# A change to a kernel

A Trainium2 kernel in raw Bass. Each change is traced through the code before it is run; then its result is given, and at the end why.

## The inputs

From the reference program:

~~~python
kernel_name = 'mk_hybrid_d1_jaxref_r8_4f498b'
~~~

The reference program's inputs, by name, type and shape:

~~~text
L0_attn_a_residual: float32 [2, 1024, 128]
L0_attn_a_w_fc: float32 [128, 128]
L0_attn_a_w_proj: float32 [128, 128]
L0_attn_a_ln_g: float32 [128]
L0_attn_a_ln_b: float32 [128]
L0_attn_b_Wq: float32 [128, 128]
L0_attn_b_bq: float32 [128]
L0_attn_b_Wk: float32 [128, 128]
L0_attn_b_bk: float32 [128]
L0_attn_b_Wv: float32 [128, 128]
L0_attn_b_bv: float32 [128]
L0_attn_b_Wbeta: float32 [128, 16]
L0_attn_b_bbeta: float32 [16]
L0_attn_b_Wo: float32 [128, 128]
L0_attn_b_bo: float32 [128]
L0_ffn_W1: float32 [8, 128, 512]
L0_ffn_b1: float32 [8, 512]
L0_ffn_W2: float32 [8, 512, 128]
L0_ffn_b2: float32 [8, 128]
~~~

## The kernel

This version passes the check below. Parts that the changes do not touch are left out, as marked.

~~~python
from contextlib import ExitStack
import concourse.bass as bass
from concourse import mybir
ALU = mybir.AluOpType
ACT = mybir.ActivationFunctionType
F32 = mybir.dt.float32
AX_X = mybir.AxisListType.X
P = 128
C = 128
NB = 2
BLK = 8
QT_ = 4
NT = 2
NQ = NT * BLK // QT_
GB = P // NB
NE = 8
FF = 512
FC = FF // P
AH = 4
AD = C // AH
NM = 4
H = 16
D = C // H
R = 2 * D
PW = 3 * C + H
SEG = 16
EPS = 1e-5
ROUND = 2.0 ** 23
ROUND_S = 1.5 * 2.0 ** 23
Y_STAGES = ("bias2", "bias2ed", "project", "out", "outed")
def spread(own, other):
    s, other, n_other, filling = [], list(other), len(other), False
    for n, stage in enumerate(own):
        s.append(stage)
        filling = stage[0] in ("down", "mix") or filling and stage[0] not in ("weigh", "mixed")
        while n_other - len(other) < n_other * (n + 1) // len(own):
            if filling and other[0][0] in Y_STAGES:
                break
            s.append(other.pop(0))
    return s + other
def attend_in(q):
    return [("stats", "Y", q), ("norm", "Y", q), ("stats", "Z", q), ("norm", "Z", q)]
def attend(q):
    s = [("turn", "x", "Z", q)]
    for h in range(AH):
        s.append(("score", q, h))
        if h:
            s.append(("mix", q, h - 1))
    return s + [("mix", q, AH - 1), ("mixed", q)]
def route(f):
    return [("stats", "F", f), ("norm", "F", f), ("route", f)]
def routed(f):
    return [("turn", "x", "F", f), ("turn", "w", f), ("bias2", f), ("bias2ed", f)]
def experts(f, more, before=None, last=False):
    s = []
    for e in range(NE + last):
        own = []
        if e < NE:
            own += [("up", f, e, c) for c in range(FC)]
        down = (f, e - 1) if e else before
        if down:
            own += [("down", *down, i) for i in range(QT_)] + [("weigh", *down)]
        s += spread(own, more.get(e, []))
    return s
def project(q):
    return [("turn", "x", "D", q)] + [("project", q, i) for i in range(QT_)] + [("lengths", q)]
def transfers(t):
    return ([("turn", "P", t, n) for n in range(2)] + [("turn", "Q", t, n) for n in range(2)]
            + [("unfold", t, n) for n in range(2)] + [("add", t)])
def chain(t):
    return [("state", t, g) for g in range(GB if t == 0 else GB - 1)]
def read_out(t):
    s = [("turn", "S", t, n) for n in range(2)]
    if t == 0:
        s.append(("carry", 0))
    s += [("read", t, j) for j in range(BLK)]
    for n in range(2):
        s += [("turn", "O", t, n), ("out", t, n), ("outed", t, n)]
    return s
def plan():
    def block(t, *js):
        return [("block", t, j) for j in js]
    def norm_d(q):
        return [("stats", "D", q), ("norm", "D", q)]
    s = [("stats", "Y", 0), ("norm", "Y", 0), ("stats", "Z", 0), ("stats", "Y", 1), ("norm", "Z", 0),
         ("norm", "Y", 1), ("stats", "Z", 1)]
    s += attend(0)[:3] + [("norm", "Z", 1)] + attend(0)[3:]
    a1 = attend(1)
    s += a1[:2] + route(0)[:1] + a1[2:4] + route(0)[1:] + a1[4:] + route(1)[:1] + routed(0)
    s += experts(0, {0: route(1)[1:], 3: routed(1), 4: attend_in(2), 6: attend_in(3)})
    s += experts(1, {0: norm_d(0), 1: project(0) + [("turn", "x", "Z", 2)], 2: [("turn", "x", "Z", 3)], 3: [("keys", 0)] + block(0, 0), 5: block(0, 1),
                     7: block(0, 2)}, before=(0, NE - 1), last=True)
    s += norm_d(1) + attend(2)[1:3] + project(1) + attend(2)[3:]
    s += route(2)[:1] + block(0, 3) + [("keys", 1)] + route(2)[1:]
    s += spread(attend(3)[1:], block(0, 4, 5)) + routed(2) + route(3)
    s += experts(2, {0: block(0, 6), 2: block(0, 7), 3: routed(3), 4: transfers(0)})
    c0 = chain(0)
    s += experts(3, {0: c0[:8] + norm_d(2), 1: c0[8:16] + project(2), 2: c0[16:24] + [("keys", 2)], 3: c0[24:34] + block(1, 0), 4: c0[34:44], 5: c0[44:54] + block(1, 1), 6: c0[54:]},
                 before=(2, NE - 1), last=True)
    s += read_out(0)
    s += route(4) + norm_d(3) + routed(4) + project(3)
    s += experts(4, {0: block(1, 2) + [("keys", 3)], 2: block(1, 3), 4: block(1, 4), 5: route(5), 6: routed(5), 7: block(1, 5)})
    c1 = chain(1)
    s += experts(5, {0: block(1, 6), 2: block(1, 7), 3: transfers(1)} | {e: c1[16 * (e - 4):16 * (e - 3)] for e in range(4, 8)},
                 before=(4, NE - 1), last=True)
    s += read_out(1) + route(6) + routed(6)
    s += experts(6, {1: route(7), 4: routed(7)}) + experts(7, {}, before=(6, NE - 1), last=True)
    return s
def layer_kernel(nc, residual, w_fc, w_proj, ln_g, ln_b, Wq, bq, Wk, bk, Wv, bv, Wbeta, bbeta, Wo, bo,
                 W1, b1, W2, b2, out):
    stages = plan()
    def order(*kinds):
        return {s: n for n, s in enumerate(x for x in stages if x[0] in kinds)}
    norm_no = order("norm")
    turn_no = order("turn")
# ... lines 116 to 122 left out
        elif s[0] in ("bias2", "project", "out"):
# ... lines 124 to 127 left out
    for s in stages:
        if s[0] == "score":
            z_no[s] = z
            z += NM
        elif s[0] == "up":
            z_no[s] = z
            z += 1
    block_no, state_no, unfold_no, read_no = order("block"), order("state"), order("unfold"), order("read")
    out_no = order("out")
    with ExitStack() as ctx:
        def sb(name, shape):
            return ctx.enter_context(nc.sbuf_tensor(name, [P, *shape], F32))
        def bank(name):
            return ctx.enter_context(nc.psum_tensor(name, [P, 512], F32))
        def sem(name):
            return ctx.enter_context(nc.semaphore(name))
        X = sb("X", [NB * BLK, C])
        w1 = sb("w1", [NE, FF])
        w2 = sb("w2", [NE, FC, C])
        b1_rows = sb("b1_rows", [P])
        b1_cols = sb("b1_cols", [NE * FC])
        b2_rows = sb("b2_rows", [C])
        wfc = sb("wfc", [C])
        wproj = sb("wproj", [C])
        wfc4 = sb("wfc4", [NM, AH, AD])
        table_k = sb("table_k", [NM, AH, P])
        table_v = sb("table_v", [NM, AD])
        gain = sb("gain", [1])
        shift = sb("shift", [1])
        w_in = sb("w_in", [PW])
        b_in = sb("b_in", [PW])
# ... lines 159 to 165 left out
        mv = sb("mv", [2, QT_, 2])
        var_eps = sb("var_eps", [2, QT_])
        rstd = sb("rstd", [2, QT_])
        YN = sb("YN", [4, QT_, C])
        zT = sb("zT", [2, QT_ * P])
        dT = sb("dT", [2, QT_ * P])
        xT = sb("xT", [4, QT_ * P])
        rt = sb("rt", [8, QT_])
        hit = sb("hit", [QT_, NE])
        wt = sb("wt", [4, QT_, NE])
        wT = sb("wT", [2, QT_ * P])
        hid = sb("hid", [2, 4, 512])
        qkvb = sb("qkvb", [BLK, PW])
        nkb = sb("nkb", [BLK, C])
        beta = sb("beta", [QT_, H])
        kn = sb("kn", [3, QT_, H])
        M = sb("M", [R, H, D])
        tmp = sb("tmp", [R, H, D])
        dl = sb("dl", [R, H])
        res = sb("res", [NB, BLK, R, H])
        pT = sb("pT", [D, P])
        qT = sb("qT", [D, P])
        first = sb("first", [NB, D])
        unfolded = sb("unfolded", [2, H, D, NB, SEG])
        ST = sb("ST", [D, P])
        S = sb("S", [D, H, D])
        O = sb("O", [BLK, H, D])
        oT = pT
        TB = [bank(f"TB{i}") for i in range(2)]
        ZB = [bank(f"ZB{i}") for i in range(2)]
        YB = [bank(f"YB{i}") for i in range(2)]
        CB = ctx.enter_context(nc.psum_tensor("CB", [P, NB, GB, D], F32))
        x_in = [sem(f"x_in{q}") for q in range(NQ)]
        consts_in = sem("consts_in")
        w_in_in = sem("w_in_in")
        ff_in = sem("ff_in")
# ... lines 202 to 214 left out
        y_used = sem("y_used")
        route_ready = sem("route_ready")
        beta_ready = sem("beta_ready")
        keys_ready = sem("keys_ready")
        length2_ready = sem("length2_ready")
        length_ready = sem("length_ready")
        blocks_done = sem("blocks_done")
        unfold_zeroed = sem("unfold_zeroed")
        unfold_in = [sem(f"unfold_in{i}") for i in range(2)]
        state_full = sem("state_full")
        state_ready = sem("state_ready")
        o_ready = sem("o_ready")
        stored = sem("stored")
        dve_done = sem("dve_done")
        N_SMALL = 7
        def quad(t, q):
            return t[:, q * QT_:(q + 1) * QT_, :]
        def flat(ap):
            return ap.rearrange("p a b -> p (a b)")
        def x_dram(a, q, b):
            t, half = divmod(q, 2)
            return a[b].rearrange("(t g j) c -> t g j c", t=NT, j=BLK)[t, :, half * QT_:(half + 1) * QT_, :]
        def x_rows(q, b):
            return X[b * GB:(b + 1) * GB, q * QT_:(q + 1) * QT_, :]
        def turned(s):
            return 2 + turn_no[s] + 1
        block = ctx.enter_context(nc.Block())
        @block.sync
        def _(sp):
            for b in range(NB):
                sp.dma_start(x_rows(0, b), x_dram(residual, 0, b)).then_inc(x_in[0], 16)
            sp.dma_start(wfc[:, :], w_fc).then_inc(consts_in, 16)
            sp.dma_start(wproj[:, :], w_proj).then_inc(consts_in, 16)
            sp.dma_start(gain[:, :], ln_g.rearrange("(c o) -> c o", o=1)).then_inc(consts_in, 16)
            sp.dma_start(shift[:, :], ln_b.rearrange("(c o) -> c o", o=1)).then_inc(consts_in, 16)
            sp.dma_start(b1_rows[0:NE * FC, :], b1.rearrange("e (c p) -> (e c) p", p=P)).then_inc(consts_in, 16)
            sp.dma_start(b2_rows[0:NE, :], b2).then_inc(consts_in, 16)
            sp.dma_start(b_out[0:1, :], bo.rearrange("(o c) -> o c", o=1)).then_inc(consts_in, 16)
            for q in range(1, NQ):
                for b in range(NB):
                    sp.dma_start(x_rows(q, b), x_dram(residual, q, b)).then_inc(x_in[q], 16)
            for e in range(NE):
                sp.dma_start(w1[:, e, :], W1[e]).then_inc(ff_in, 16)
                sp.dma_start(w2[:, e, :, :], W2[e].rearrange("(c p) d -> p c d", p=P)).then_inc(ff_in, 16)
            at = 0
            for w, bias in ((Wq, bq), (Wk, bk), (Wv, bv), (Wbeta, bbeta)):
                n = w.shape[1]
                sp.dma_start(w_in[:, at:at + n], w).then_inc(w_in_in, 16)
                sp.dma_start(b_in[:, at:at + n],
                             bias.rearrange("(o c) -> o c", o=1).broadcast_to([P, n])).then_inc(w_in_in, 16)
                at += n
            sp.dma_start(w_out[:, :], Wo).then_inc(w_in_in, 16)
            def unfold(t, seg):
                n = t * (GB // SEG) + seg
                if n >= 2:
                    was, part = divmod(n - 2, GB // SEG)
                    last = min((part + 1) * SEG, GB if was == 0 else GB - 1) - 1
                    sp.wait_ge(state_full, state_no["state", was, last] + 1)
                sp.wait_ge(turn_used, turned(("turn", "P", t, 1)))
                for h in range(H):
                    sp.dma_start(unfolded[h * D:(h + 1) * D, n % 2, h, :, :, :],
                                 pT[h:P:H, :, :].rearrange("x e (b g) -> x e b g", b=NB)
                                 [:, :, :, seg * SEG:(seg + 1) * SEG]).then_inc(unfold_in[n % 2], 16)
            sp.wait_ge(unfold_zeroed, 1)
            for s in stages:
                if s[0] == "unfold":
                    unfold(s[1], s[2])
                elif s[0] == "state" and s[2] in (SEG, 2 * SEG):
                    unfold(s[1], s[2] // SEG + 1)
            for q in range(NQ):
                sp.wait_ge(y_used, y_no["down", NQ + q, NE - 1] + 1)
                for b in range(NB):
                    sp.dma_start(x_dram(out, q, b), x_rows(q, b)).then_inc(stored, 16)
            sp.wait_ge(stored, 16 * NQ * NB)
        @block.gpsimd
        def _(pool):
            pool.memset(ident[:, :], 1.0).then_inc(pool_consts, 1)
            pool.wait_ge(pool_consts, 1)
            pool.affine_select(out=ident[:, :], in_=ident[:, :], compare_op=ALU.is_equal, fill=0.0, base=0,
                               pattern=[[-1, P]], channel_multiplier=1).then_inc(ident_ready, 1)
            pool.memset(halves[:, 0:P], -0.5)
            pool.memset(halves[:, P:2 * P], 0.5).then_inc(pool_consts, 1)
            pool.wait_ge(pool_consts, 2)
            pool.memset(table_k[:, :, :, :], 0.0)
            pool.memset(ones[:, :], 1.0)
            pool.iota(numbers[:, :], pattern=[[1, NE]], base=0, channel_multiplier=0,
                      allow_small_or_imprecise_dtypes=True)
            pool.memset(ST[:, :, 0:P:GB], 0.0).then_inc(pool_consts, 1)
            unfold_set = False
            for s in stages:
                if s[0] == "stats":
                    n = norm_no["norm", s[1], s[2]]
                    pool.wait_ge(var_ready, n + 1)
                    pool.tensor_scalar(var_eps[:, n % 2, :], mv[:, n % 2, :, 1], EPS, 1.0, ALU.add,
                                       ALU.mult).then_inc(eps_added, 1)
                    pool.wait_ge(eps_added, n + 1)
                    pool.tensor_tensor(rstd[:, n % 2, :], var_eps[:, n % 2, :], halves[:, 0:QT_],
                                       ALU.pow).then_inc(rstd_ready, 1)
                elif s[0] == "lengths":
                    pool.wait_ge(length2_ready, s[1] + 1)
                    pool.tensor_tensor(flat(kn[:, 1, :, :]), flat(kn[:, 0, :, :]), halves[:, P:P + QT_ * H],
                                       ALU.pow).then_inc(length_ready, 1)
                if not unfold_set and s[0] == "up":
                    unfold_set = True
                    pool.memset(unfolded[:, :, :, :, :, :], 0.0).then_inc(unfold_zeroed, 1)
        @block.tensor
        def _(pe):
            fills = [0]
            def turn(parts, n):
                bank_ = TB[n % 2]
                if n >= 2:
                    pe.wait_ge(turn_used, n - 1)
                for at, ap, rows, cols in parts:
                    last = pe.transpose(bank_[0:rows, at:at + cols], ap, ident[0:cols, 0:cols])
                last.then_inc(turn_full, 1)
            def y_bank(key):
                n = y_no[key]
                if n >= 2:
                    pe.wait_ge(y_used, n - 1)
                return YB[n % 2]
            pe.wait_ge(ident_ready, 1)
            pe.wait_ge(consts_in, 16 * N_SMALL)
            pe.wait_ge(wfc4_ready, 1)
            turn([(m * P, flat(wfc4[:, m, :, :]), P, P) for m in range(NM)], 0)
            turn([(0, wproj[:, :], P, P), (P, b1_rows[0:NE * FC, :], P, NE * FC)], 1)
            pe.wait_ge(pool_consts, 3)
            unfolds = 0
            for s in stages:
                kind = s[0]
                if kind == "turn":
                    n = 2 + turn_no[s]
                    what = s[1]
                    if what == "x":
                        k = norm_no["norm", s[2], s[3]]
                        pe.wait_ge(norm_ready, k + 1)
                        turn([(i * P, YN[:, k % 4, i, :], P, P) for i in range(QT_)], n)
                    elif what == "w":
                        pe.wait_ge(route_ready, s[2] + 1)
                        turn([(i * P, wt[:, s[2] % 4, i, :], NE, P) for i in range(QT_)], n)
                    elif what == "P":
                        pe.wait_ge(blocks_done, s[2] + 1)
                        turn([(i * P, flat(M[:, D:R, :, 4 * s[3] + i]), P, P) for i in range(4)], n)
                    elif what == "Q":
                        pe.wait_ge(blocks_done, s[2] + 1)
                        turn([(i * P, flat(M[:, 4 * s[3] + i, :, :]), P, P) for i in range(4)], n)
                    elif what == "S":
                        pe.wait_ge(state_ready, GB if s[2] == 0 else 2 * GB)
                        turn([(i * P, ST[:, 4 * s[3] + i, :], P, P) for i in range(4)], n)
                    elif what == "O":
                        pe.wait_ge(o_ready, read_no["read", s[2], 4 * s[3] + 3] + 1)
                        turn([(i * P, O[:, 4 * s[3] + i, :, :].rearrange("p h d -> p (h d)"), P, P)
                              for i in range(4)], n)
                elif kind == "score":
                    q, h = s[1:]
                    pe.wait_ge(turn_used, turned(("turn", "x", "Z", q)))
                    for m in range(NM):
# ... lines 371 to 373 left out
                        pe.matmul(ZB[z % 2][:, :], table_k[:, m, h, :], zT[:, q % 2, :], start=True,
                                  stop=True).then_inc(z_full, 1)
                elif kind == "mix":
                    q, h = s[1:]
# ... lines 378 to 380 left out
                    yb = YB[y_no["mix", q] % 2]
                    pe.wait_ge(squared, NM * (k + 1))
                    for i in range(QT_):
                        for m in range(NM):
# ... lines 385 to 397 left out
                elif kind == "up":
                    f, e, c = s[1:]
                    if e == 0 and c == 0:
                        pe.wait_ge(ff_in, 16 * 2 * NE)
                        pe.wait_ge(turn_used, turned(("turn", "x", "F", f)))
                    z = z_no[s]
                    if z >= 2:
                        pe.wait_ge(z_used, z - 1)
                    pe.matmul(ZB[z % 2][:, :], w1[:, e, c * P:(c + 1) * P], xT[:, f % 4, :], start=True,
                              stop=True).then_inc(z_full, 1)
                elif kind == "down":
                    f, e, i = s[1:]
                    u = f * NE + e
                    if i == 0:
                        y_bank(("down", f, e))
                        pe.wait_ge(z_used, z_no["up", f, e, FC - 1] + 1)
                    yb = YB[y_no["down", f, e] % 2]
                    for c in range(FC):
# ... lines 416 to 419 left out
                elif kind == "project":
# ... lines 421 to 424 left out
                    pe.matmul(y_bank(s)[:, 0:PW], dT[:, q % 2, i * P:(i + 1) * P], w_in[:, :], start=True,
                              stop=True).then_inc(y_full, 1)
                elif kind == "add":
                    t = s[1]
# ... lines 429 to 457 left out
        def _(act):
# ... lines 459 to 466 left out
            act.activation(table_v[:, :, :], TB[1][:, 0:C].rearrange("p (m d) -> p m d", m=NM), ACT.Copy)
            act.activation(b1_cols[:, :], TB[1][:, P:P + NE * FC], ACT.Copy).then_inc(turn_used, 1)
            for s in stages:
                kind = s[0]
                if kind == "turn":
# ... lines 472 to 474 left out
                    four = tb[:, :].rearrange("p (i t) -> p i t", i=4)
                    what = s[1]
                    if what == "x" and s[2] == "Z":
                        act.wait_ge(consts_in, 16 * N_SMALL)
                        ins = act.activation(zT[:, s[3] % 2, :], tb[:, :], ACT.Identity, bias=shift[:, 0:1],
                                             scale=gain[:, 0:1])
                    elif what == "x" and s[2] == "F":
                        ins = act.activation(xT[:, s[3] % 4, :], tb[:, :], ACT.Copy)
                    elif what == "x":
                        ins = act.activation(dT[:, s[3] % 2, :], tb[:, :], ACT.Copy)
                    elif what == "w":
                        ins = act.activation(wT[0:NE, s[2] % 2, :], tb[0:NE, :], ACT.Copy)
                    elif what == "P":
                        ins = act.activation(pT[:, 4 * s[3]:4 * s[3] + 4, :], four, ACT.Copy)
                    elif what == "Q":
                        ins = act.activation(qT[:, 4 * s[3]:4 * s[3] + 4, :], four, ACT.Copy)
# ... lines 491 to 493 left out
                    elif what == "O":
                        ins = act.activation(oT[:, 4 * s[3]:4 * s[3] + 4, :], four, ACT.Copy)
                    ins.then_inc(turn_used, 1)
                elif kind == "score":
                    k = score_no[s]
                    for m in range(NM + 1):
                        if m < NM:
                            z = z_no[s] + m
                            act.wait_ge(z_full, z + 1)
                            act.activation(hid[:, k % 2, m, :], ZB[z % 2][:, :], ACT.Relu).then_inc(z_used, 1)
                        if m:
                            act.wait_ge(z_used, z_no[s] + m)
# ... lines 506 to 515 left out
                elif kind == "lengths":
                    q = s[1]
                    act.wait_ge(y_used, y_no["project", q, QT_ - 1] + 1)
                    if q:
                        act.wait_ge(keys_ready, q)
                    act.activation(beta[:, :, :], qkvb[:, (q % 2) * QT_:(q % 2 + 1) * QT_, 3 * C:PW], ACT.Sigmoid).then_inc(beta_ready, 1)
                elif kind == "state":
                    t, g = s[1:]
                    act.wait_ge(state_full, state_no[s] + 1)
                    to = ST[:, :, g + 1:P:GB].rearrange("p d b -> p b d") if g < GB - 1 else first[:, :, :]
                    act.activation(to, CB[:, :, g, :], ACT.Copy).then_inc(state_ready, 1)
                elif kind == "carry":
                    act.wait_ge(turn_full, 2 + turn_no["turn", "S", 0, 1] + 1)
# ... lines 529 to 532 left out
        def _(dve):
            links = [0]
            def link(ins):
                links[0] += 1
                ins.then_inc(dve_done, 1)
                dve.wait_ge(dve_done, links[0])
            dve.wait_ge(consts_in, 16 * N_SMALL)
            for m in range(NM):
                last = dve.tensor_copy(wfc4[:, m, :, :], wfc[:, m * AD:(m + 1) * AD]
# ... lines 542 to 544 left out
            for s in stages:
# ... lines 546 to 643 left out
                elif kind == "keys":
# ... lines 645 to 650 left out
                    def over_row(a):
                        return a.rearrange("p j (h o) -> p j h o", o=1).to_broadcast([P, QT_, H, D])
                    link(dve.tensor_tensor(k4, k4, over_row(kn[:, 2, :, :]), ALU.mult))
                    dve.wait_ge(beta_ready, q + 1)
                    link(dve.tensor_scalar(kn[:, 0, :, :], beta[:, :, :], -1.0, None, ALU.mult))
                    dve.tensor_tensor(nkb[:, js, :].rearrange("p j (h e) -> p j h e", h=H), k4,
                                      over_row(kn[:, 0, :, :]), ALU.mult).then_inc(keys_ready, 1)
                    dve.wait_ge(keys_ready, q + 1)
                elif kind == "block":
                    b, j = s[1:]
                    def over_rows(a):
                        return a.rearrange("p (o c) -> p o c", o=1).to_broadcast([P, R, C])
                    k_j, q_j = over_rows(qkvb[:, j, C:2 * C]), over_rows(qkvb[:, j, 0:C])
                    v_j = qkvb[:, j, 2 * C:3 * C].rearrange("p (h d) -> p d h", h=H)
                    m3 = M[:, :, :, :].rearrange("p r h e -> p r (h e)")
                    t3 = tmp[:, :, :, :].rearrange("p r h e -> p r (h e)")
                    sums = tmp[:, :, :, :].rearrange("p r h e -> p (r h) e")
                    if j == 0:
                        if b:
                            dve.wait_ge(turn_full, 2 + turn_no["turn", "Q", b - 1, 1] + 1)
                        dve.tensor_scalar(dl[:, 0:D, :], v_j, -1.0, None, ALU.mult)
                        link(dve.tensor_copy(dl[:, D:R, :],
                                             qkvb[:, j, C:2 * C].rearrange("p (h d) -> p d h", h=H)))
                    else:
                        link(dve.tensor_tensor(t3, m3, k_j, ALU.mult))
                        link(dve.tensor_reduce(flat(dl[:, :, :]), sums, AX_X, ALU.add))
                        link(dve.tensor_tensor(dl[:, 0:D, :], dl[:, 0:D, :], v_j, ALU.subtract))
                    to = M if j == 0 else tmp
                    nkb_j = nkb[:, j, :].rearrange("p (o h e) -> p o h e", o=1, h=H).to_broadcast([P, R, H, D])
                    link(dve.tensor_tensor(to[:, :, :, :],
                                           dl[:, :, :].rearrange("p r (h o) -> p r h o", o=1)
                                           .to_broadcast([P, R, H, D]), nkb_j, ALU.mult))
                    if j == 0:
                        rows = M[:, D:R, :, :].rearrange("p r h e -> p (r h e)")
                        for e in range(D):
                            diag = rows[:, e * C + e:(e + 1) * C:D]
                            last = dve.tensor_scalar(diag, diag, 1.0, None, ALU.add)
                        link(last)
                    elif j < BLK - 1:
                        link(dve.tensor_tensor(m3, m3, t3, ALU.add))
                    else:
                        dve.tensor_tensor(m3, m3, t3, ALU.add).then_inc(blocks_done, 1)
                        dve.wait_ge(blocks_done, b + 1)
                    link(dve.tensor_tensor(t3, m3, q_j, ALU.mult))
                    link(dve.tensor_reduce(flat(res[:, b, j, :, :]), sums, AX_X, ALU.add))
                elif kind == "read":
                    b, j = s[1:]
                    if j == 0:
                        dve.wait_ge(turn_used, turned(("turn", "S", b, 1)))
                        if b:
                            dve.wait_ge(turn_full, 2 + turn_no["turn", "O", b - 1, 1] + 1)
# ... lines 702 to 705 left out
                    link(dve.tensor_reduce(o_j, t4, AX_X, ALU.add))
                    dve.tensor_tensor(o_j, o_j, res[:, b, j, 0:D, :], ALU.add).then_inc(o_ready, 1)
                    dve.wait_ge(o_ready, read_no[s] + 1)
_INS = ["L0_attn_a_residual", "L0_attn_a_w_fc", "L0_attn_a_w_proj", "L0_attn_a_ln_g", "L0_attn_a_ln_b",
        "L0_attn_b_Wq", "L0_attn_b_bq", "L0_attn_b_Wk", "L0_attn_b_bk", "L0_attn_b_Wv", "L0_attn_b_bv",
        "L0_attn_b_Wbeta", "L0_attn_b_bbeta", "L0_attn_b_Wo", "L0_attn_b_bo",
        "L0_ffn_W1", "L0_ffn_b1", "L0_ffn_W2", "L0_ffn_b2"]
def kernel(**inputs):
# ... lines 714 to 719 left out
    for name in _INS:
        a = _np.ascontiguousarray(inputs[name])
        arrays[f"in_{name}"] = a
        args.append(nc.dram_tensor(f"in_{name}", a.shape, _mybir.dt.from_np(a.dtype), kind="ExternalInput").ap())
    shape = inputs["L0_attn_a_residual"].shape
    args.append(nc.dram_tensor("out_0", shape, _mybir.dt.float32, kind="ExternalOutput").ap())
# ... lines 726 to 729 left out
~~~

## The check

Each version is built for the chip and then run in the instruction-level simulator with its race detector on. The run must end, and the outputs must be finite and agree with the reference within bounds. A version can fail by a data race, a semaphore race, a deadlock, NaN or inf, wrong values, a read of memory that it has not written, or a refusal by the build. The simulator fills memory that was never written with NaN and refuses most reads of bytes that still belong to an earlier tile.

## Change 1, to the kernel above

~~~diff
--- before.py
+++ after.py
@@ -37,74 +37,105 @@
             if filling and other[0][0] in Y_STAGES:
                 break
             s.append(other.pop(0))
+            if s[-1][0] in ("bias2", "out"):
+                s.append(other.pop(0))
     return s + other
-def attend_in(q):
-    return [("stats", "Y", q), ("norm", "Y", q), ("stats", "Z", q), ("norm", "Z", q)]
 def attend(q):
-    s = [("turn", "x", "Z", q)]
+    s = []
     for h in range(AH):
         s.append(("score", q, h))
         if h:
             s.append(("mix", q, h - 1))
     return s + [("mix", q, AH - 1), ("mixed", q)]
+def norm(what, q):
+    return [("stats", what, q), ("norm", what, q)]
+def turn_x(what, q):
+    return [("turn", "x", what, q)]
 def route(f):
-    return [("stats", "F", f), ("norm", "F", f), ("route", f)]
-def routed(f):
-    return [("turn", "x", "F", f), ("turn", "w", f), ("bias2", f), ("bias2ed", f)]
-def experts(f, more, before=None, last=False):
-    s = []
-    for e in range(NE + last):
-        own = []
-        if e < NE:
-            own += [("up", f, e, c) for c in range(FC)]
-        down = (f, e - 1) if e else before
-        if down:
-            own += [("down", *down, i) for i in range(QT_)] + [("weigh", *down)]
-        s += spread(own, more.get(e, []))
-    return s
+    return [("route", f), ("turn", "w", f), ("bias2", f), ("bias2ed", f)]
+def experts(units, more):
+    s, before = [], []
+    for unit in units:
+        own = [("up", *unit, c) for c in range(FC)] + before
+        before = [("down", *unit, i) for i in range(QT_)] + [("weigh", *unit)]
+        s += spread(own, more.get(unit, []))
+    return s + before
+def passes(*fs):
+    return [(f, e) for f in fs for e in range(NE)]
 def project(q):
-    return [("turn", "x", "D", q)] + [("project", q, i) for i in range(QT_)] + [("lengths", q)]
+    return [("project", q, i) for i in range(QT_)] + [("lengths", q)]
+def blocks(t, half):
+    s = [("block", t, j, part) for j in range(half * QT_, (half + 1) * QT_) for part in range(4)]
+    return s + [("block", t, BLK, 3)] * half
 def transfers(t):
     return ([("turn", "P", t, n) for n in range(2)] + [("turn", "Q", t, n) for n in range(2)]
             + [("unfold", t, n) for n in range(2)] + [("add", t)])
 def chain(t):
     return [("state", t, g) for g in range(GB if t == 0 else GB - 1)]
-def read_out(t):
-    s = [("turn", "S", t, n) for n in range(2)]
-    if t == 0:
-        s.append(("carry", 0))
-    s += [("read", t, j) for j in range(BLK)]
-    for n in range(2):
-        s += [("turn", "O", t, n), ("out", t, n), ("outed", t, n)]
-    return s
+def turn_states(t):
+    return [("turn", "S", t, n) for n in range(2)] + [("carry", 0)] * (t == 0)
+def read(t, half):
+    return [("read", t, j) for j in range(half * QT_, (half + 1) * QT_)]
+def put_out(t, half):
+    return [("turn", "O", t, half), ("out", t, half), ("outed", t, half)]
+def mingle(*lists):
+    at = [((n + 0.5) / len(l), k, n) for k, l in enumerate(lists) for n in range(len(l))]
+    return [lists[k][n] for _, k, n in sorted(at)]
 def plan():
-    def block(t, *js):
-        return [("block", t, j) for j in js]
-    def norm_d(q):
-        return [("stats", "D", q), ("norm", "D", q)]
-    s = [("stats", "Y", 0), ("norm", "Y", 0), ("stats", "Z", 0), ("stats", "Y", 1), ("norm", "Z", 0),
-         ("norm", "Y", 1), ("stats", "Z", 1)]
-    s += attend(0)[:3] + [("norm", "Z", 1)] + attend(0)[3:]
-    a1 = attend(1)
-    s += a1[:2] + route(0)[:1] + a1[2:4] + route(0)[1:] + a1[4:] + route(1)[:1] + routed(0)
-    s += experts(0, {0: route(1)[1:], 3: routed(1), 4: attend_in(2), 6: attend_in(3)})
-    s += experts(1, {0: norm_d(0), 1: project(0) + [("turn", "x", "Z", 2)], 2: [("turn", "x", "Z", 3)], 3: [("keys", 0)] + block(0, 0), 5: block(0, 1),
-                     7: block(0, 2)}, before=(0, NE - 1), last=True)
-    s += norm_d(1) + attend(2)[1:3] + project(1) + attend(2)[3:]
-    s += route(2)[:1] + block(0, 3) + [("keys", 1)] + route(2)[1:]
-    s += spread(attend(3)[1:], block(0, 4, 5)) + routed(2) + route(3)
-    s += experts(2, {0: block(0, 6), 2: block(0, 7), 3: routed(3), 4: transfers(0)})
-    c0 = chain(0)
-    s += experts(3, {0: c0[:8] + norm_d(2), 1: c0[8:16] + project(2), 2: c0[16:24] + [("keys", 2)], 3: c0[24:34] + block(1, 0), 4: c0[34:44], 5: c0[44:54] + block(1, 1), 6: c0[54:]},
-                 before=(2, NE - 1), last=True)
-    s += read_out(0)
-    s += route(4) + norm_d(3) + routed(4) + project(3)
-    s += experts(4, {0: block(1, 2) + [("keys", 3)], 2: block(1, 3), 4: block(1, 4), 5: route(5), 6: routed(5), 7: block(1, 5)})
-    c1 = chain(1)
-    s += experts(5, {0: block(1, 6), 2: block(1, 7), 3: transfers(1)} | {e: c1[16 * (e - 4):16 * (e - 3)] for e in range(4, 8)},
-                 before=(4, NE - 1), last=True)
-    s += read_out(1) + route(6) + routed(6)
-    s += experts(6, {1: route(7), 4: routed(7)}) + experts(7, {}, before=(6, NE - 1), last=True)
+    def taken(stages, n):
+        out = stages[:n]
+        del stages[:n]
+        return out
+    s = norm("Y", 0) + norm("Z", 0) + turn_x("Z", 0) + attend(0) + norm("F", 0) + turn_x("F", 0)
+    s += experts(passes(0), {(0, 0): route(0), (0, 3): norm("Y", 1), (0, 4): norm("Z", 1), (0, 5): turn_x("Z", 1)})
+    m = blocks(0, 0)
+    a = attend(1)
+    s += norm("D", 0) + taken(a, 1) + turn_x("D", 0) + project(0) + taken(a, 3) + [("keys", 0)]
+    s += spread(a, taken(m, 5)) + norm("F", 1) + turn_x("F", 1)
+    more = {(1, u): taken(m, 2) for u in range(NE)}
+    more[1, 0] += route(1)
+    more[1, 6] += norm("Y", 2)
+    more[1, 7] += norm("Z", 2) + turn_x("Z", 2)
+    s += experts(passes(1), more)
+    m += blocks(0, 1)
+    a = attend(2)
+    s += norm("D", 1) + taken(a, 1) + turn_x("D", 1) + project(1) + taken(a, 3) + [("keys", 1)]
+    s += spread(a, taken(m, 5)) + norm("F", 2) + turn_x("F", 2)
+    more = {(2, u): taken(m, 2) for u in range(NE)}
+    more[2, 0] += route(2)
+    more[2, 5] += norm("Y", 3)
+    more[2, 6] += norm("Z", 3) + turn_x("Z", 3) + transfers(0)
+    c = chain(0)
+    more[2, 7] += taken(c, 8)
+    s += experts(passes(2), more)
+    m += blocks(1, 0)
+    a = attend(3)
+    s += norm("D", 2) + taken(a, 1) + turn_x("D", 2) + project(2) + mingle(taken(a, 3), taken(c, 6)) + [("keys", 2)]
+    s += spread(a, mingle(taken(m, 6), taken(c, 10))) + norm("F", 3) + turn_x("F", 3)
+    more = {(3, u): mingle(taken(m, 3), taken(c, 8)) for u in range(5)}
+    more[3, 0] += route(3)
+    more[3, 5] = turn_states(0) + read(0, 0)[:2]
+    more[3, 6] = read(0, 0)[2:] + put_out(0, 0)
+    more[3, 7] = norm("F", 4) + turn_x("F", 4) + read(0, 1)[:2]
+    more[4, 0] = route(4) + norm("D", 3) + turn_x("D", 3)
+    more[4, 1] = project(3) + read(0, 1)[2:]
+    m += blocks(1, 1)
+    more[4, 2] = put_out(0, 1)
+    more[4, 3] = [("keys", 3)] + taken(m, 2)
+    for u in range(4, NE):
+        more[4, u] = taken(m, 2)
+    more[4, 7] = norm("F", 5) + turn_x("F", 5) + more[4, 7]
+    for u in range(4):
+        more[5, u] = taken(m, 2)
+    more[5, 0] += route(5)
+    more[5, 3] = taken(m, 99) + transfers(1)
+    c = chain(1)
+    for u in range(4, NE):
+        more[5, u] = taken(c, 10)
+    s += experts(passes(3, 4, 5), more)
+    s += c + turn_states(1) + read(1, 0) + put_out(1, 0) + norm("F", 6) + turn_x("F", 6)
+    more = {(6, 0): route(6) + read(1, 1), (6, 1): put_out(1, 1), (6, 5): norm("F", 7), (6, 6): turn_x("F", 7), (6, 7): route(7)}
+    s += experts(passes(6, 7), more)
     return s
 def layer_kernel(nc, residual, w_fc, w_proj, ln_g, ln_b, Wq, bq, Wk, bk, Wv, bv, Wbeta, bbeta, Wo, bo,
                  W1, b1, W2, b2, out):
@@ -132,7 +163,7 @@
         elif s[0] == "up":
             z_no[s] = z
             z += 1
-    block_no, state_no, unfold_no, read_no = order("block"), order("state"), order("unfold"), order("read")
+    state_no, unfold_no, read_no = order("state"), order("unfold"), order("read")
     out_no = order("out")
     with ExitStack() as ctx:
         def sb(name, shape):
@@ -144,12 +175,8 @@
         X = sb("X", [NB * BLK, C])
         w1 = sb("w1", [NE, FF])
         w2 = sb("w2", [NE, FC, C])
-        b1_rows = sb("b1_rows", [P])
         b1_cols = sb("b1_cols", [NE * FC])
         b2_rows = sb("b2_rows", [C])
-        wfc = sb("wfc", [C])
-        wproj = sb("wproj", [C])
-        wfc4 = sb("wfc4", [NM, AH, AD])
         table_k = sb("table_k", [NM, AH, P])
         table_v = sb("table_v", [NM, AD])
         gain = sb("gain", [1])
@@ -169,7 +196,7 @@
         YN = sb("YN", [4, QT_, C])
         zT = sb("zT", [2, QT_ * P])
         dT = sb("dT", [2, QT_ * P])
-        xT = sb("xT", [4, QT_ * P])
+        xT = sb("xT", [2, QT_ * P])
         rt = sb("rt", [8, QT_])
         hit = sb("hit", [QT_, NE])
         wt = sb("wt", [4, QT_, NE])
@@ -181,6 +208,7 @@
         kn = sb("kn", [3, QT_, H])
         M = sb("M", [R, H, D])
         tmp = sb("tmp", [R, H, D])
+        by_q = sb("by_q", [R, H, D])
         dl = sb("dl", [R, H])
         res = sb("res", [NB, BLK, R, H])
         pT = sb("pT", [D, P])
@@ -190,6 +218,9 @@
         ST = sb("ST", [D, P])
         S = sb("S", [D, H, D])
         O = sb("O", [BLK, H, D])
+        early = M[:, :, :, :].rearrange("p r h e -> p (r h e)")
+        wfc, wproj, b1_rows = (early[:, i * C:(i + 1) * C] for i in range(3))
+        wfc4 = early[:, 3 * C:(3 + NM) * C].rearrange("p (m h d) -> p m h d", m=NM, h=AH)
         oT = pT
         TB = [bank(f"TB{i}") for i in range(2)]
         ZB = [bank(f"ZB{i}") for i in range(2)]
@@ -218,7 +249,9 @@
         keys_ready = sem("keys_ready")
         length2_ready = sem("length2_ready")
         length_ready = sem("length_ready")
-        blocks_done = sem("blocks_done")
+        m_ready = sem("m_ready")
+        by_q_ready = sem("by_q_ready")
+        res_ready = sem("res_ready")
         unfold_zeroed = sem("unfold_zeroed")
         unfold_in = [sem(f"unfold_in{i}") for i in range(2)]
         state_full = sem("state_full")
@@ -243,8 +276,8 @@
         def _(sp):
             for b in range(NB):
                 sp.dma_start(x_rows(0, b), x_dram(residual, 0, b)).then_inc(x_in[0], 16)
-            sp.dma_start(wfc[:, :], w_fc).then_inc(consts_in, 16)
-            sp.dma_start(wproj[:, :], w_proj).then_inc(consts_in, 16)
+            sp.dma_start(wfc, w_fc).then_inc(consts_in, 16)
+            sp.dma_start(wproj, w_proj).then_inc(consts_in, 16)
             sp.dma_start(gain[:, :], ln_g.rearrange("(c o) -> c o", o=1)).then_inc(consts_in, 16)
             sp.dma_start(shift[:, :], ln_b.rearrange("(c o) -> c o", o=1)).then_inc(consts_in, 16)
             sp.dma_start(b1_rows[0:NE * FC, :], b1.rearrange("e (c p) -> (e c) p", p=P)).then_inc(consts_in, 16)
@@ -314,6 +347,16 @@
                     pool.wait_ge(length2_ready, s[1] + 1)
                     pool.tensor_tensor(flat(kn[:, 1, :, :]), flat(kn[:, 0, :, :]), halves[:, P:P + QT_ * H],
                                        ALU.pow).then_inc(length_ready, 1)
+                elif s[0] == "block" and s[3] == 3 and s[2] < BLK:
+                    b, j = s[1:3]
+                    n = b * BLK + j
+                    pool.wait_ge(m_ready, n + 1)
+                    if n:
+                        pool.wait_ge(res_ready, n)
+                    pool.tensor_tensor(by_q[:, :, :, :].rearrange("p r h e -> p r (h e)"),
+                                       M[:, :, :, :].rearrange("p r h e -> p r (h e)"),
+                                       qkvb[:, j, 0:C].rearrange("p (o c) -> p o c", o=1).to_broadcast([P, R, C]),
+                                       ALU.mult).then_inc(by_q_ready, 1)
                 if not unfold_set and s[0] == "up":
                     unfold_set = True
                     pool.memset(unfolded[:, :, :, :, :, :], 0.0).then_inc(unfold_zeroed, 1)
@@ -336,7 +379,7 @@
             pe.wait_ge(consts_in, 16 * N_SMALL)
             pe.wait_ge(wfc4_ready, 1)
             turn([(m * P, flat(wfc4[:, m, :, :]), P, P) for m in range(NM)], 0)
-            turn([(0, wproj[:, :], P, P), (P, b1_rows[0:NE * FC, :], P, NE * FC)], 1)
+            turn([(0, wproj, P, P), (P, b1_rows[0:NE * FC, :], P, NE * FC)], 1)
             pe.wait_ge(pool_consts, 3)
             unfolds = 0
             for s in stages:
@@ -352,10 +395,10 @@
                         pe.wait_ge(route_ready, s[2] + 1)
                         turn([(i * P, wt[:, s[2] % 4, i, :], NE, P) for i in range(QT_)], n)
                     elif what == "P":
-                        pe.wait_ge(blocks_done, s[2] + 1)
+                        pe.wait_ge(m_ready, BLK * (s[2] + 1))
                         turn([(i * P, flat(M[:, D:R, :, 4 * s[3] + i]), P, P) for i in range(4)], n)
                     elif what == "Q":
-                        pe.wait_ge(blocks_done, s[2] + 1)
+                        pe.wait_ge(m_ready, BLK * (s[2] + 1))
                         turn([(i * P, flat(M[:, 4 * s[3] + i, :, :]), P, P) for i in range(4)], n)
                     elif what == "S":
                         pe.wait_ge(state_ready, GB if s[2] == 0 else 2 * GB)
@@ -403,7 +446,7 @@
                     z = z_no[s]
                     if z >= 2:
                         pe.wait_ge(z_used, z - 1)
-                    pe.matmul(ZB[z % 2][:, :], w1[:, e, c * P:(c + 1) * P], xT[:, f % 4, :], start=True,
+                    pe.matmul(ZB[z % 2][:, :], w1[:, e, c * P:(c + 1) * P], xT[:, f % 2, :], start=True,
                               stop=True).then_inc(z_full, 1)
                 elif kind == "down":
                     f, e, i = s[1:]
@@ -479,7 +522,7 @@
                         ins = act.activation(zT[:, s[3] % 2, :], tb[:, :], ACT.Identity, bias=shift[:, 0:1],
                                              scale=gain[:, 0:1])
                     elif what == "x" and s[2] == "F":
-                        ins = act.activation(xT[:, s[3] % 4, :], tb[:, :], ACT.Copy)
+                        ins = act.activation(xT[:, s[3] % 2, :], tb[:, :], ACT.Copy)
                     elif what == "x":
                         ins = act.activation(dT[:, s[3] % 2, :], tb[:, :], ACT.Copy)
                     elif what == "w":
@@ -657,42 +700,50 @@
                                       over_row(kn[:, 0, :, :]), ALU.mult).then_inc(keys_ready, 1)
                     dve.wait_ge(keys_ready, q + 1)
                 elif kind == "block":
-                    b, j = s[1:]
-                    def over_rows(a):
-                        return a.rearrange("p (o c) -> p o c", o=1).to_broadcast([P, R, C])
-                    k_j, q_j = over_rows(qkvb[:, j, C:2 * C]), over_rows(qkvb[:, j, 0:C])
-                    v_j = qkvb[:, j, 2 * C:3 * C].rearrange("p (h d) -> p d h", h=H)
+                    b, j, part = s[1:]
                     m3 = M[:, :, :, :].rearrange("p r h e -> p r (h e)")
                     t3 = tmp[:, :, :, :].rearrange("p r h e -> p r (h e)")
-                    sums = tmp[:, :, :, :].rearrange("p r h e -> p (r h) e")
-                    if j == 0:
-                        if b:
+                    if part == 0:
+                        if j == 0:
+                            link(dve.tensor_copy(dl[:, D:R, :],
+                                                 qkvb[:, j, C:2 * C].rearrange("p (h d) -> p d h", h=H)))
+                        else:
+                            k_j = qkvb[:, j, C:2 * C].rearrange("p (o c) -> p o c", o=1).to_broadcast([P, R, C])
+                            link(dve.tensor_tensor(t3, m3, k_j, ALU.mult))
+                    elif part == 1:
+                        v_j = qkvb[:, j, 2 * C:3 * C].rearrange("p (h d) -> p d h", h=H)
+                        if j == 0:
+                            link(dve.tensor_scalar(dl[:, 0:D, :], v_j, -1.0, None, ALU.mult))
+                        else:
+                            link(dve.tensor_reduce(flat(dl[:, :, :]),
+                                                   tmp[:, :, :, :].rearrange("p r h e -> p (r h) e"), AX_X, ALU.add))
+                            link(dve.tensor_tensor(dl[:, 0:D, :], dl[:, 0:D, :], v_j, ALU.subtract))
+                    elif part == 2:
+                        if j == 0 and b:
                             dve.wait_ge(turn_full, 2 + turn_no["turn", "Q", b - 1, 1] + 1)
-                        dve.tensor_scalar(dl[:, 0:D, :], v_j, -1.0, None, ALU.mult)
-                        link(dve.tensor_copy(dl[:, D:R, :],
-                                             qkvb[:, j, C:2 * C].rearrange("p (h d) -> p d h", h=H)))
+                        to = M if j == 0 else tmp
+                        nkb_j = nkb[:, j, :].rearrange("p (o h e) -> p o h e", o=1, h=H).to_broadcast([P, R, H, D])
+                        link(dve.tensor_tensor(to[:, :, :, :],
+                                               dl[:, :, :].rearrange("p r (h o) -> p r h o", o=1)
+                                               .to_broadcast([P, R, H, D]), nkb_j, ALU.mult))
                     else:
-                        link(dve.tensor_tensor(t3, m3, k_j, ALU.mult))
-                        link(dve.tensor_reduce(flat(dl[:, :, :]), sums, AX_X, ALU.add))
-                        link(dve.tensor_tensor(dl[:, 0:D, :], dl[:, 0:D, :], v_j, ALU.subtract))
-                    to = M if j == 0 else tmp
-                    nkb_j = nkb[:, j, :].rearrange("p (o h e) -> p o h e", o=1, h=H).to_broadcast([P, R, H, D])
-                    link(dve.tensor_tensor(to[:, :, :, :],
-                                           dl[:, :, :].rearrange("p r (h o) -> p r h o", o=1)
-                                           .to_broadcast([P, R, H, D]), nkb_j, ALU.mult))
-                    if j == 0:
-                        rows = M[:, D:R, :, :].rearrange("p r h e -> p (r h e)")
-                        for e in range(D):
-                            diag = rows[:, e * C + e:(e + 1) * C:D]
-                            last = dve.tensor_scalar(diag, diag, 1.0, None, ALU.add)
-                        link(last)
-                    elif j < BLK - 1:
-                        link(dve.tensor_tensor(m3, m3, t3, ALU.add))
-                    else:
-                        dve.tensor_tensor(m3, m3, t3, ALU.add).then_inc(blocks_done, 1)
-                        dve.wait_ge(blocks_done, b + 1)
-                    link(dve.tensor_tensor(t3, m3, q_j, ALU.mult))
-                    link(dve.tensor_reduce(flat(res[:, b, j, :, :]), sums, AX_X, ALU.add))
+                        n = b * BLK + j
+                        if j:
+                            dve.wait_ge(by_q_ready, n)
+                            dve.tensor_reduce(flat(res[:, b, j - 1, :, :]),
+                                              by_q[:, :, :, :].rearrange("p r h e -> p (r h) e"), AX_X,
+                                              ALU.add).then_inc(res_ready, 1)
+                            dve.wait_ge(res_ready, n)
+                        if j == 0:
+                            rows = M[:, D:R, :, :].rearrange("p r h e -> p (r h e)")
+                            for e in range(D):
+                                diag = rows[:, e * C + e:(e + 1) * C:D]
+                                last = dve.tensor_scalar(diag, diag, 1.0, None, ALU.add)
+                        elif j < BLK:
+                            last = dve.tensor_tensor(m3, m3, t3, ALU.add)
+                        if j < BLK:
+                            last.then_inc(m_ready, 1)
+                            dve.wait_ge(m_ready, n + 1)
                 elif kind == "read":
                     b, j = s[1:]
                     if j == 0:
~~~

### Trace

1. The diff, in order.
- `spread` pops one more stage after `bias2` or `out`.
- The plan helpers and `plan()` are rewritten; blocks become `("block", t, j, part)`, with a ninth `(t, BLK, 3)`.
- `block_no` goes.
- `wfc`, `wproj`, `b1_rows` and `wfc4` become views of `M`. `xT` goes from 4 slots to 2. `by_q` is added.
- `blocks_done` becomes `m_ready`, `by_q_ready` and `res_ready`.
- Pool gains a multiply per block. PE turns P and Q wait on `m_ready`. The DVE block is split in four parts.

2. Block counts. `blocks(0,0)` has 16 stages: attend(1) takes 5 and pass 1 takes 2,2,2,2,2,1, so all are done. `blocks(0,1)` has 17: 5, then 2 for each of (2,0)..(2,5) = 12, so all precede `transfers(0)` in (2,6). `blocks(1,0)` has 16: 6, then 3,3,3,1. `blocks(1,1)` has 17: 10 in pass 4 and 2,2,2,1 in pass 5, before `transfers(1)` at the end of (5,3). Chain 0: 8+6+10+5*8 = 64. Chain 1: 40 plus 23 = 63. The counts are exact, and P and Q turns always follow the block stages they need.

3. Do the new semaphores meet? DVE part 3 at n=0 increments `m_ready` to 1. Pool waits `m_ready` 1, writes `by_q`, and posts `by_q_ready` 1. At n=1 DVE waits `by_q_ready` 1, reduces into `res[0,0]`, posts `res_ready` 1, then updates M and posts `m_ready` 2. Pool n=1 waits `m_ready` 2 and `res_ready` 1. At (0,8) n=8: DVE waits `by_q_ready` 8, writes `res[0,7]`, `res_ready` 8, no `m_ready`. At (1,0) n=8: no reduce, `m_ready` 9; Pool waits 9 and `res_ready` 8. Last, (1,8) n=16: `by_q_ready` 16, `res_ready` 16. Each semaphore has one incrementing engine. PE waits 8 and 16, which are the totals after each t.

4. Is M overwritten while Pool reads it? For j>0 the add follows `dve.wait_ge(by_q_ready, n)`, which covers Pool's read of block n-1. For (1,0) part 2, the preceding (0,8) waited for 8, and `turn_full` of Q(0,1) covers PE's reads. `by_q` itself is protected by Pool's `res_ready` wait. Pool also reads `qkvb[:, j, 0:C]`; project(2) and project(3) come after (0,8) in DVE order, so the Pool reads are complete before those stages. Closed if DVE is the writer; ACT's wait on project's `y_used` fits that, though the writing line is left out.

5. Can Pool and DVE deadlock? Pool now blocks in block stages before later `stats` and `lengths`. Both engines walk the same list, and each Pool wait on another engine names a DVE increment at the same or an earlier stage; DVE waits on Pool name work at the same or earlier stages. No cycle. Operands: fp32 SBUF `tensor_tensor` with a broadcast input, the output separate; no PSUM, which GpSimd cannot touch according to the Trainium skill.

6. The early views. 7*128 = 896 floats fit within M's 16*16*8 = 2048. The four views take disjoint ranges: 128 floats each for `wfc`, `wproj` and `b1_rows`, 512 for `wfc4`. PE turns 0 and 1 read `wfc4`, `wproj` and `b1_rows`; `wfc` is read by DVE's own copies into `wfc4`, which DVE's later waits on its own increments cover. The first M write is block (0,0) part 2, after DVE's project(0) and keys(0). keys waits on `beta_ready`, ACT's increment after project(0), and PE matmuls complete in program order after those turns. Part 2 at j=0 writes every row of M. Closed.

7. Split parts leave `tmp` and `dl` live between stages. Reads of t=0 run in (3,5)..(4,1); blocks(1,0) ended in (3,3) and blocks(1,1) starts in (4,3). All `lengths` and `keys` fall between finished halves. Other DVE stages between parts (mixed, weigh, norm) are left out, so use of `tmp` there cannot be seen.

8. `xT[f % 2]`. Turn F4 sits in (3,7), after all `up(2)`; F5 in (4,7), after `up(3)`; F6 after pass 5; F7 in (6,6), after `up(5)`. ACT's copy waits on the transposes, which PE issues after those matmuls and completes in order. The transpose for each f also precedes its first `up`, because `spread` returns `s + other`.

9. Y banks. Can `bias2` or `project` enter between downs? At (5,0), six extras over nine own: bias2 is due at n=7, is broken by `filling`, and pops with bias2ed after weigh. At (6,1) `out` also falls after weigh. At (4,0) bias2 comes at n=3, on an `up`. In each attend, projects precede mix 0, so the mix bank is never cycled against itself.

10. Data order on X. F4 (3,7) follows put_out(0,0) (3,6); F5 follows (4,2); F6 and F7 follow their outs. D3 in (4,0) raises a question: own is 4 ups, 4 downs of (3,7), weigh; extras are 7. `stats D 3` pops at n=6 (49//9 = 5), `norm D 3` at n=7, weigh(3,7) at n=8. So D3 would normalise quad 3 without expert 7's contribution.

11. How this bears on the check: the earlier version put `norm_d(0)` in `experts(1, {0: ...}, before=(0, NE-1))`. There 2*5//9 = 1 at n=4, so `stats D 0` also preceded weigh(0,7), in an earlier quad whose states feed every later row. That version met the bounds. The new order has the same kind of omission, for the last quad only, with D0, D1 and D2 now after their weighs. The left-out weigh and stats lines decide its size; it remains a risk rather than a certain failure.

12. Space. Removed: 896 floats and 1024 of xT; added 2048: net 128 floats, 512 B. Printed large buffers come to 51664 floats, printed small ones to 482; seven left-out lines hold at least w_out, b_out, ident, halves, ones and numbers, perhaps 820 floats with statistics. About 52970 floats, 211880 B, against about 208 KiB. It fits by roughly 1 KiB, on an estimate of the left-out sizes.

13. Forecast: new synchronisation closes. The riskiest new access is Pool's read of M, closed by `dve.wait_ge(by_q_ready, n)` before the add. Remaining risks, in order met: a tight SBUF total at the build, then wrong values from D3's early statistics. A pass is the likelier end.

Verdict before the run: it passes the check (chance of passing: 69 in 100).

### Result

The version read memory that it had not written, or went out of bounds.

~~~text
RuntimeError: Attempt to read data for sbuf tensor res (id: 44) accessed memory that's uninitialized
~~~

## Trying a fix

The message says that a read touched bytes of `res` that nothing had written; it names no index. Step 2 counts `blocks(1,1)` as 10 stages in pass 4 and 2, 2, 2, 1 in pass 5, but overlooks an assignment. The loop `for u in range(4):` gives the seventeenth stage, `("block", 1, 8, 3)`, to `more[5, 3]` and removes it from `m`. The added line `more[5, 3] = taken(m, 99) + transfers(1)` then replaces that list, and `taken(m, 99)` is empty. Part 3 writes `res[:, b, j - 1, :, :]`, so `res[:, 1, 7, :, :]` is never written, yet `read` (1, 7) adds its rows `0:D`. A repair has to keep the stage ahead of `read` (1, 7). Extending the list does so at the line that loses it. The other reassignment, of `more[4, 7]`, carries its old list along.

~~~diff
--- before.py
+++ after.py
@@ -129,5 +129,5 @@
         more[5, u] = taken(m, 2)
     more[5, 0] += route(5)
-    more[5, 3] = taken(m, 99) + transfers(1)
+    more[5, 3] += taken(m, 99) + transfers(1)
     c = chain(1)
     for u in range(4, NE):
~~~

With `+=`, DVE meets `("block", 1, 8, 3)`, waits for `by_q_ready` 16, which Pool's last block posts, and writes `res[1, 7]` long before `read(1, 1)`. Nothing waits for a further `m_ready`, and unit (5, 3) merely carries eight extra stages instead of seven. No space is added. The risk left is the one of step 10: D3 is normalised before `weigh` (3, 7), which may exceed the bounds on values. A pass is somewhat likelier. Chance of passing: 66 in 100.

The patched version gave wrong values.

~~~text
output 0 (2, 1024, 128): relative error 5.951e-02 (under 2e-2 is asked for); farthest at (0, 797, 35): 0.16414499282836914 for -2.339660167694092
~~~

### A second try, on top of the first

The first fault is gone: the run now ends, and wrong values that the uninitialised read had hidden appear. Step 10 found their likely cause. The farthest element, row 797 of batch 0, is 512 + 35 * 8 + 5, so j is 5 in the second half, which `x_dram` makes quad 3. The reported 5.951e-02 exceeds 2e-2. In unit (4, 0), `spread` places `stats` D3 after the seventh of nine own stages and `norm` D3 after the eighth, both before `weigh` (3, 7). Attention b therefore normalises that quad without expert 7. The change set this off by adding `norm("D", 3)` to `more[4, 0]`. A repair must put those stages behind that `weigh`; unit (4, 1) is the first that begins there, and it already holds `project(3)`, which needs them.

~~~diff
--- before.py
+++ after.py
@@ -118,6 +118,6 @@
     more[3, 6] = read(0, 0)[2:] + put_out(0, 0)
     more[3, 7] = norm("F", 4) + turn_x("F", 4) + read(0, 1)[:2]
-    more[4, 0] = route(4) + norm("D", 3) + turn_x("D", 3)
-    more[4, 1] = project(3) + read(0, 1)[2:]
+    more[4, 0] = route(4)
+    more[4, 1] = norm("D", 3) + turn_x("D", 3) + project(3) + read(0, 1)[2:]
     m += blocks(1, 1)
     more[4, 2] = put_out(0, 1)
~~~

In (4, 1) ten extras meet nine own stages: `stats`, `norm`, the turn and one `project` fall on the four `up` stages, and the rest follow `weigh` (4, 0). All still precede `keys` 3 in (4, 3). In (4, 0), `bias2` now waits until after `weigh` (3, 7), as step 9 found for (5, 0). The order of norms and turns is unchanged, and no space is added. Left-out lines leave some risk, but a pass is likely. Chance of passing: 90 in 100.

The patched version passed the check.

The run bears out both causes: with `+=` alone the uninitialised read was gone, and with D3 moved as well the values agree. It does not show each effect of the move apart, and the patched version was not run on a chip. The patch cures both faults. It gives up D3's overlap with unit (4, 0). `range(3)` in the pass 5 loop would mend the lost stage equally.

## Why change 1 failed

The rule for the lost stage comes from the code: assigning to a dictionary key replaces the list stored there, and `taken` has already removed those stages from `m`. No wait needs the lost `res_ready`, so nothing stalls. A chip would be harmed too: stale SBUF contents would be added into `O` (not run). Before the change, each block reduced its own `res[:, b, j, :, :]` in its own stage.

The rule for the second fault: stages in one `DVE` list act on `X` in list order, and `spread` keeps only `Y_STAGES` out of a unit's downs. `stats` and `norm` are not among them, and in (4, 0) `bias2` has been popped before the downs, so nothing there holds them behind `weigh`. The lines of `stats`, `norm` and `weigh` are left out; that they run on DVE and read or write `X` is inferred from the plan and from the runs. The old plan put `norm_d(3)` after `experts(3, ...)`, whose `last=True` had finished every `weigh` of the pass.

The trace in hindsight. Step 2 went wrong: "2,2,2,1 in pass 5, before `transfers(1)` at the end of (5,3). ... The counts are exact". It counted what `taken` removes from `m` and assumed that all of it reaches `more`. Following the lists to the returned plan would have shown 16 of 17 stages.

Step 3's "Last, (1,8) n=16: `by_q_ready` 16, `res_ready` 16" inherits the error: in the failing version `res_ready` ends at 15. Step 13 called Pool's read of `M` the riskiest access and never asked who writes `res[1, 7]`.

Step 10 was right about D3, but step 11 excused it with a bad comparison. In the earlier version only `stats D 0` preceded weigh(0,7). With two extras over nine own stages, 2*9//9 = 2 is reached only at n=8, so `norm D 0` followed that weigh. In the new order `norm D 3` precedes its weigh too, so the data itself is incomplete and not just the statistics. The first try's run shows that the bounds do not admit this; the patched version has both stages after the weigh.

To carry over. When a schedule is built by removing stages from a list into dictionary entries, trace each entry to the returned plan and look for a later `=` on the same key; for a reduction moved to a later stage, check that the final extra stage survives. Where stages are interleaved by a ratio, compute the place of each reader against the last writer of its data, and do not excuse an early reader by an older case without computing that case as well.
